# A change to a kernel

A Trainium2 kernel in raw Bass. Each change is traced through the code before it is run; then its result is given, and at the end why.

## The inputs

From the reference program:

~~~python
kernel_name = 'mk_hybrid_d1_jaxref_r4_0a09bd'
~~~

The reference program's inputs, by name, type and shape:

~~~text
L0_attn_a_sequence: float32 [1, 4096, 256]
L0_attn_a_A: float32 [256, 16]
L0_attn_a_W_B: float32 [16, 256]
L0_attn_a_b_B: float32 [16]
L0_attn_a_W_C: float32 [16, 256]
L0_attn_a_b_C: float32 [16]
L0_attn_a_W_Delta: float32 [1, 256]
L0_attn_a_b_Delta: float32 [1]
L0_attn_a_bias_Delta: float32 [1]
L0_attn_b_Wq: float32 [256, 256]
L0_attn_b_bq: float32 [256]
L0_attn_b_Wk: float32 [256, 256]
L0_attn_b_bk: float32 [256]
L0_attn_b_Wv: float32 [256, 256]
L0_attn_b_bv: float32 [256]
L0_attn_b_Wo: float32 [256, 256]
L0_attn_b_bo: float32 [256]
L0_ffn_theta: float32 [256, 256]
L0_ffn_phi: float32 [256, 256]
L0_ffn_theta_noise: float32 [256, 256]
L0_ffn_phi_noise: float32 [256, 256]
~~~

## The kernel

This version passes the check below. Parts that the changes do not touch are left out, as marked.

~~~python
from contextlib import ExitStack
import numpy as np
import concourse.bass as bass
from concourse import mybir
F32 = mybir.dt.float32
BF16 = mybir.dt.bfloat16
ACT = mybir.ActivationFunctionType
ALU = mybir.AluOpType
AXX = mybir.AxisListType.X
P = 128
S = 4096
D = 256
DH = D // P
NT = S // P
TPC = 4
CH = TPC * P
NC = S // CH
NS = 16
CPT = P // NS
# ... lines 20 to 24 left out
H = 16
DK = D // H
EPS = 1e-5
NPART = 3
Q_SLOTS = (0, 0, 0, 1, 1, 2)
# ... lines 30 to 59 left out
def make_sems(nc, ctx, stage, names):
    return [ctx.enter_context(nc.semaphore(f"{stage}_{n}")) for n in names.split()]
def looped(eng, n, body):
    with eng.Fori(0, n - 1) as i:
        body(i, True)
    body(n - 1, False)
def later(n):
    return not isinstance(n, int) or n > 0
def ends_apart(eng, n, body):
    body(0, True, False)
    with eng.Fori(1, n - 1) as i:
        body(i, False, False)
    body(n - 1, False, True)
# ... lines 73 to 79 left out
        last = nc.vector.bn_aggr(mem.mv[:, t, :], mem.six[:, t, :])
    last.then_inc(done, 1)
def norm_tiles(nc, mem, chunk, done):
    for k in range(TPC):
        t = chunk * TPC + k
        last = nc.vector.tensor_scalar(mem.xn[:, k, :], mem.x[:, t, :], mem.mv[:, t, 0:1],
                                       mem.rstd[:, t, 0:1], ALU.subtract, ALU.mult)
    last.then_inc(done, 1)
def transpose_chunk(nc, out, src, ident):
    for h in range(DH):
        for k in range(TPC):
            last = nc.tensor.transpose(out[:, h, k * P:(k + 1) * P], src[:, k, h * P:(h + 1) * P], ident[:])
    return last
def norm_and_project(nc, mem, io):
    with ExitStack() as ctx:
        def sb(name, shape, dt):
            return ctx.enter_context(nc.sbuf_tensor(name, shape, dt))
# ... lines 97 to 100 left out
        xnt = sb("np_xnt", [P, DH, CH], F32)
        rest = sb("np_rest", [P, DH, CH], F32)
        soft = sb("np_soft", [P, S], F32)
        std = sb("np_std", [P, NT, 1], F32)
        tp = ctx.enter_context(nc.psum_tensor("np_tp", [P, DH, CH], F32))
# ... lines 106 to 110 left out
        x_loaded = make_sems(nc, ctx, "np", "x0 x1 x2 x3")
        with nc.Block() as block:
# ... lines 113 to 146 left out
            def _(dve):
# ... lines 148 to 167 left out
                def chunk(i, more):
                    dve.wait_ge(t_ready, i + 1)
                    if more:
                        norm_tiles(nc, mem, i + 1, xn_ready)
                    dve.wait_ge(mid_ready, i + 1)
                    nc.vector.tensor_tensor(mem.xp[:, 2, :, bass.ts(i, CH)], rest[:], mem.xp[:, 1, :, bass.ts(i, CH)],
                                            ALU.subtract).then_inc(lo_ready, 1)
                    dve.wait_ge(proj_ready, i + 1)
                    for n, dst in enumerate((mem.b_rep, mem.c_rep, mem.delta)):
                        last = nc.vector.tensor_scalar(dst[:, bass.ts(i, CH)], pb[:, n, :], bias[:, n:n + 1], None,
                                                       ALU.add)
                    last.then_inc(proj_read, 1)
# ... lines 180 to 186 left out
            def _(act):
# ... lines 188 to 191 left out
                with act.Fori(0, NC) as i:
# ... lines 193 to 196 left out
                    nc.scalar.activation(mem.xp[:, 0, :, bass.ts(i, CH)], xnt[:], ACT.Copy).then_inc(hi_ready, 1)
                    act.wait_ge(rest_ready, i + 1)
                    nc.scalar.activation(mem.xp[:, 1, :, bass.ts(i, CH)], rest[:], ACT.Copy).then_inc(mid_ready, 1)
# ... lines 200 to 204 left out
            def _(pe):
                pe.wait_ge(consts, 1)
                pe.wait_ge(loaded, 48)
                pe.wait_ge(xn_ready, 1)
                transpose_chunk(nc, tp, mem.xn, mem.ident).then_inc(t_ready, 1)
                def chunk(i, more):
                    pe.wait_ge(xnt_ready, i + 1)
                    for n in range(3):
                        for h in range(DH):
                            last = nc.tensor.matmul(pb[:, n, :], w_bcd[:, h, n, :], xnt[:, h, :],
                                                    start=(h == 0), stop=(h == DH - 1))
                    last.then_inc(proj_ready, 1)
                    if more:
                        pe.wait_ge(xn_ready, i + 2)
                        pe.wait_ge(proj_read, i + 1)
                        transpose_chunk(nc, tp, mem.xn, mem.ident).then_inc(t_ready, 1)
                looped(pe, NC, chunk)
def selective_scan(nc, mem):
    with ExitStack() as ctx:
        def sb(name, shape, dt):
            return ctx.enter_context(nc.sbuf_tensor(name, shape, dt))
# ... lines 226 to 234 left out
        (xr_ready, w_done, decay_ready, u_done, scan_done, carry_saved, hc_done, y_done, y_copied, y_turned,
         x_added, act_passed, pool_passed) = make_sems(
            nc, ctx, "ss", "xr w decay u scan carry hc y ycopied yturned xadded actpassed poolpassed")
        with nc.Block() as block:
            @block.tensor
            def _(pe):
# ... lines 241 to 255 left out
                def chunk(c, first, last_chunk):
# ... lines 257 to 280 left out
            def _(act):
                act.sem_inc(scan_done, 2)
                act.sem_inc(y_turned, 1)
                def copy_y(k):
                    act.wait_ge(y_done, k * NJH + 2)
                    act.wait_ge(y_turned, k)
                    nc.scalar.activation(ysb[:], yb[:], ACT.Copy).then_inc(y_copied, 1)
                def chunk(c, first, last_chunk):
                    for j in range(NJ):
                        wait_apart(act, scan_done, c * NJ + j + 1, act_passed)
                        nc.scalar.activation(decay[:, j % 2, :], mem.delta[:, bass.ts(c, SC)], ACT.Exp,
                                             scale=mem.a_scale[:, j:j + 1]).then_inc(decay_ready, 1)
                        if j % NJH == 2 and not (first and j < NJH):
                            copy_y(c * DH + j // NJH)
# ... lines 295 to 297 left out
            def _(dve):
                dve.sem_inc(w_done, 2)
                dve.sem_inc(x_added, 1)
                def add_y(k, tile, half):
                    dve.wait_ge(y_turned, k + 1)
                    xs = mem.x[:, bass.ds(tile, TPS), half * P:(half + 1) * P]
                    nc.vector.tensor_tensor(xs, ty[:], xs, ALU.add).then_inc(x_added, 1)
                def times_b(c, j, n):
                    dve.wait_ge(xr_ready, n + 1)
                    nc.vector.tensor_tensor(w[:, j % 2, :], xr[:, j % 2, :], mem.b_rep[:, bass.ts(c, SC)],
                                            ALU.mult).then_inc(w_done, 1)
                def chunk(c, first, last_chunk):
                    for j in range(NJ):
# ... lines 311 to 313 left out
                        nc.vector.scalar_tensor_tensor(u[:, b, :], decay[:, b, :], -1.0, w[:, b, :], ALU.add,
                                                       ALU.mult).then_inc(u_done, 1)
# ... lines 316 to 322 left out
                        nc.vector.tensor_tensor_scan(st[:, b, :], decay[:, b, :], u[:, b, :], mem.carry[:, j:j + 1],
                                                     ALU.mult, ALU.add).then_inc(scan_done, 1)
# ... lines 325 to 333 left out
            def _(pool):
                pool.sem_inc(carry_saved, NJ)
                pool.sem_inc(hc_done, 2)
                pool.sem_inc(y_done, 2)
                def chunk(c, first, last_chunk):
                    for j in range(NJ):
                        n, b = c * NJ + j, j % 2
                        wait_apart(pool, scan_done, n + 3, pool_passed)
                        nc.gpsimd.tensor_copy(mem.carry[:, j:j + 1], st[:, b, SC - 1:SC]).then_inc(carry_saved, 1)
                        wait_apart(pool, y_done, n + 1, pool_passed)
                        nc.gpsimd.tensor_tensor(hc[:, b, :], st[:, b, :], mem.c_rep[:, bass.ts(c, SC)],
                                                ALU.mult).then_inc(hc_done, 1)
                ends_apart(pool, NSC, chunk)
def ffn_weights(nc, mem, io):
    with ExitStack() as ctx:
        def sb(name, shape, dt):
            return ctx.enter_context(nc.sbuf_tensor(name, shape, dt))
        ang = sb("angle", [P, DH, 2, D], F32)
        noise = sb("angle_noise", [P, DH, 2, D], F32)
        turns = sb("angle_turns", [P, DH, 2, D], F32)
        loaded, step, ready = make_sems(nc, ctx, "fw", "loaded step ready")
        with nc.Block() as block:
            @block.sync
            def _(sp):
                for n, (w, e) in enumerate(((io.theta, io.theta_noise), (io.phi, io.phi_noise))):
                    sp.dma_start(ang[:, :, n, :], w.rearrange("(h p) o -> p h o", p=P)).then_inc(loaded, 16)
                    sp.dma_start(noise[:, :, n, :], e.rearrange("(h p) o -> p h o", p=P)).then_inc(loaded, 16)
            @block.vector
            def _(dve):
                steps = Chain(dve, step)
                dve.wait_ge(loaded, 64)
# ... lines 365 to 372 left out
                nc.vector.tensor_scalar(ang[:], ang[:], PI_IN, -PI_IN, ALU.min, ALU.max).then_inc(ready, 1)
# ... lines 374 to 377 left out
def ffn(nc, mem, stage, out=None):
    with ExitStack() as ctx:
        def sb(name, shape):
            return ctx.enter_context(nc.sbuf_tensor(f"{stage}_{name}", shape, F32))
        UT = 2
        NU = NT // UT
        xn = sb("xn", [P, 2, UT, D])
        xnt = sb("xnt", [P, 2, DH, UT * P])
        sq = sb("sq", [P, 2, UT, 2, D])
        amp = sb("amp", [P, 2, UT, D])
        std = sb("std", [P, NT, 1])
        tp = ctx.enter_context(nc.psum_tensor(f"{stage}_tp", [P, 2, DH, UT * P], F32))
        ri = ctx.enter_context(nc.psum_tensor(f"{stage}_ri", [P, 2, UT, 2, D], F32))
        (std_ready, rstd_ready, xn_ready, t_ready, xnt_ready, ri_ready, sq_ready, sum_ready, amp_ready, x_ready,
         stats_done, stored, dve_passed) = make_sems(
            nc, ctx, stage, "std rstd xn t xnt ri sq sum amp x stats stored passed")
        with nc.Block() as block:
            @block.scalar
            def _(act):
                act.wait_ge(stats_done, 1)
                nc.scalar.activation(std[:], mem.mv[:, :, 1:2], ACT.Sqrt, bias=mem.eps[:, 0:1]).then_inc(std_ready, 1)
                def copy_turned(u, b):
                    act.wait_ge(t_ready, u + 1)
                    if later(u - 1):
                        act.wait_ge(ri_ready, u - 1)
                    nc.scalar.activation(xnt[:, b], tp[:, b], ACT.Copy).then_inc(xnt_ready, 1)
# ... lines 404 to 408 left out
                def pair(i, first, last_pair):
                    for b in range(2):
                        u = 2 * i + b
                        if not (last_pair and b == 1):
                            copy_turned(u + 1, 1 - b)
                        if not (first and b == 0):
                            roots(u - 1, 1 - b)
                        act.wait_ge(ri_ready, u + 1)
                        if later(u - 1):
                            act.wait_ge(amp_ready, u - 1)
                        nc.scalar.activation(sq[:, b], ri[:, b], ACT.Square).then_inc(sq_ready, 1)
# ... lines 420 to 423 left out
            def _(dve):
                def normalise(u, b):
                    if later(u - 1):
                        dve.wait_ge(t_ready, u - 1)
                    for k in range(UT):
                        t = u * UT + k
                        last = nc.vector.tensor_scalar(xn[:, b, k, :], mem.x[:, t, :], mem.mv[:, t, 0:1],
                                                       mem.rstd[:, t, 0:1], ALU.subtract, ALU.mult)
                    last.then_inc(xn_ready, 1)
                def add_amp(u, b):
                    dve.wait_ge(amp_ready, u + 1)
                    xs = mem.x[:, bass.ts(u, UT), :]
                    nc.vector.tensor_tensor(xs, xs, amp[:, b], ALU.add).then_inc(x_ready, 1)
                def stats(u):
# ... lines 438 to 441 left out
                def pair(i, first, last_pair):
                    for b in range(2):
                        u = 2 * i + b
                        if not last_pair:
                            normalise(u + 2, b)
                        if not (first and b == 0):
                            add_amp(u - 1, 1 - b)
                        dve.wait_ge(sq_ready, u + 1)
                        nc.vector.tensor_tensor(sq[:, b, :, 0, :], sq[:, b, :, 0, :], sq[:, b, :, 1, :],
                                                ALU.add).then_inc(sum_ready, 1)
                        if not (first and b == 0):
                            stats(u - 1)
                aggregate_stats(nc, mem, stats_done)
                dve.wait_ge(std_ready, 1)
                nc.vector.reciprocal(mem.rstd[:], std[:]).then_inc(rstd_ready, 1)
                dve.wait_ge(rstd_ready, 1)
# ... lines 458 to 463 left out
            def _(pe):
                def turn(u, b):
                    pe.wait_ge(xn_ready, u + 1)
                    if later(u - 1):
                        pe.wait_ge(xnt_ready, u - 1)
                    for h in range(DH):
                        for k in range(UT):
                            last = nc.tensor.transpose(tp[:, b, h, k * P:(k + 1) * P], xn[:, b, k, h * P:(h + 1) * P],
                                                       mem.ident[:])
                    last.then_inc(t_ready, 1)
                def pair(i, first, last_pair):
                    for b in range(2):
                        u = 2 * i + b
                        pe.wait_ge(xnt_ready, u + 1)
                        if later(u - 1):
                            pe.wait_ge(sq_ready, u - 1)
                        for k in range(UT):
                            for h in range(DH):
                                last = nc.tensor.matmul(ri[:, b, k, :, :], xnt[:, b, h, k * P:(k + 1) * P],
                                                        mem.w_ffn[:, h, :], start=(h == 0), stop=(h == DH - 1))
                        last.then_inc(ri_ready, 1)
                        if not last_pair:
                            turn(u + 2, b)
                turn(0, 0)
                turn(1, 1)
                ends_apart(pe, NU // 2, pair)
            if out is not None:
                @block.sync
                def _(sp):
                    ov = out.rearrange("a (t p) d -> (a p) t d", p=P)
                    with sp.Fori(0, NC) as i:
                        sp.wait_ge(x_ready, 2 * i + 2)
                        sp.dma_start(ov[:, bass.ts(i, TPC), :], mem.x[:, bass.ts(i, TPC), :]).then_inc(stored, 16)
                    sp.wait_ge(stored, 16 * NC)
def attention_project(nc, mem, io):
# ... lines 499 to 628 stand in the diff
            return ctx.enter_context(nc.sbuf_tensor(name, shape, dt))
        q_rows = sb("q_rows", [P, 2, S], BF16)
        k_rows = sb("k_rows", [P, 2, S], BF16)
        v_ones = sb("v_ones", [P, 2, NKT, VW], F32)
        prob = sb("prob", [P, PBUF, QH], F32)
        acc_sb = sb("acc_sb", [P, 2, CH], F32)
        part_max = sb("part_max", [P, QT, NC], F32)
        neg_max = sb("neg_max", [P, QT], F32)
        neg_rest = sb("neg_rest", [P, QT], F32)
        neg_parts = sb("neg_parts", [P, NPART, NT], BF16)
        max_rows = sb("max_rows", [NPART * NT, P], BF16)
        sc = ctx.enter_context(nc.psum_tensor("scores", [P, SB, CH], F32))
        acc = ctx.enter_context(nc.psum_tensor("acc", [P, CH], F32))
        mx = ctx.enter_context(nc.psum_tensor("max_scores", [P, 2, 2, CH], F32))
        (rows_loaded, ones_set, v_ready, max_ready, max_read, neg_ready, max_copied, max_moved, passed,
         s_ready, exp_done, pv_done, acc_read, split_step, stored0, stored1) = make_sems(
# ... lines 645 to 651 stand in the diff
            return (2 * h + half) * SLOTS + m + (1 if m >= TURN_AT else 0)
        def pair_bank(h, half, m):
            if isinstance(h, int) and (h, half) == (0, 0):
                return (m + 1) % 2
            return (half * SLOTS + m + (1 if m >= TURN_AT else 0)) % 2
        def turn_slot(h, half, last):
            return (2 * h + half + 1) * SLOTS + (0 if last else TURN_AT)
        def turned(half, last):
            bank = ((half + 1) * SLOTS + (0 if last else TURN_AT)) % 2
            return mx[:, bank, 0, :].bitcast(BF16)[0:NPART * NT, 0:P]
        def heads(eng, body):
            body(0, 0, True, False)
            with eng.Fori(0, (H - 2) // 2) as pair:
                body(2 * pair + 1, 1, False, False)
                body(2 * pair + 2, 0, False, False)
            body(H - 1, 1, False, True)
        with nc.Block() as block:
            @block.sync
            def _(sp):
# ... lines 671 to 678 stand in the diff
                        sp.dma_start(mem.att_t[bass.ds(h * DK, DK), half * QH + j * CH:half * QH + (j + 1) * CH],
                                     acc_sb[32 * j:32 * j + DK, half, :]).then_inc(stored[half], 16)
                    sp.dma_start(mem.sums[bass.ds(h * NC + half * 4, 4), :],
                                 acc_sb[DK:DK + 97:32, half, :]).then_inc(stored[half], 16)
                def move_max(h, half, par):
                    sp.wait_ge(max_copied, 2 * h + half + 1)
                    for n in range(NPART):
                        sp.dma_start(q_rows[KR + n:KR + n + 1, par, half * QH:(half + 1) * QH]
                                     .rearrange("o (t q) -> o t q", q=P),
                                     max_rows[n * NT + half * QT:n * NT + (half + 1) * QT, :]).then_inc(max_moved, 16)
                def head(h, par, first, last):
                    if not last:
                        if first:
                            sp.wait_ge(max_ready, 2)
                        else:
                            sp.wait_ge(s_ready, h * (4 * STEPS))
                        load(h + 1, 1 - par)
                    if not first:
                        store(h - 1, 1)
                    move_max(h, 1, par)
                    store(h, 0)
                    if not last:
                        move_max(h + 1, 0, 1 - par)
                load(0, 0)
                move_max(0, 0, 0)
                heads(sp, head)
                store(H - 1, 1)
                for s in stored:
                    sp.wait_ge(s, 16 * 5 * H)
            @block.gpsimd
            def _(pool):
# ... lines 710 to 715 left out
                def copy_v(h, par):
                    nc.gpsimd.tensor_copy(v_ones[:, par, :, 0:DK], mem.v[:, :, bass.ds(h * DK, DK)]).then_inc(v_ready, 1)
                copy_v(0, 0)
                copy_v(1, 1)
                with pool.Fori(0, (H - 2) // 2) as pair:
                    for par in range(2):
                        pool.wait_ge(pv_done, (2 * pair + par + 1) * STEPS)
                        copy_v(2 * pair + 2 + par, par)
            @block.tensor
            def _(pe):
                def max_unit(h, half, par, n):
                    t, c = n // NC, n % NC
                    if n == 0 and half == 0:
                        pe.wait_ge(rows_loaded, (h + 1) * LOAD)
# ... lines 730 to 755 left out
                def scores(h, par, t, j):
                    half, kt, n = t // NKT, t % NKT, 4 * t + j
                    if kt == 0 and j == 0:
                        pe.wait_ge(max_moved, (2 * h + half + 1) * 16 * NPART)
# ... lines 760 to 764 left out
                    nc.tensor.matmul(sc[:, n % SB, :], k_rows[0:KM, par, kt * P:(kt + 1) * P],
                                     q_rows[0:KM, par, q0:q0 + CH], start=True, stop=True).then_inc(s_ready, 1)
                def weigh(h, par, t):
                    half, kt = t // NKT, t % NKT
                    if t == 0:
                        pe.wait_ge(v_ready, h + 1)
# ... lines 771 to 792 left out
                pe.sem_inc(max_ready, 1)
# ... lines 794 to 805 left out
            def _(act):
                def copy_block(h, half):
                    act.wait_ge(pv_done, h * STEPS + (half + 1) * NKT)
                    if later(h):
                        act.wait_ge(stored[half], h * (16 * 5))
                    nc.scalar.activation(acc_sb[:, half, :], acc[:], ACT.Copy).then_inc(acc_read, 1)
# ... lines 812 to 827 left out
            def _(dve):
# ... lines 829 to 834 left out
                def split_max(h, half):
# ... lines 836 to 842 left out
                    nc.vector.tensor_tensor(neg_parts[:, 2, cols], neg_rest[:], neg_parts[:, 1, cols],
                                            ALU.subtract).then_inc(neg_ready, 1)
                def copy_turned(h, half, last=False):
                    if later(2 * h + half):
                        dve.wait_ge(max_moved, (2 * h + half) * (16 * NPART))
                    dve.wait_ge(max_ready, turn_slot(h, half, last) + 1)
                    copy = nc.vector.tensor_copy(max_rows[:], turned(half, last))
                    copy.then_inc(max_copied, 1)
                    dve.wait_ge(max_copied, 2 * h + half + 1)
                    dve.sem_inc(max_read, 1)
# ... lines 853 to 863 left out
                dve.sem_inc(max_read, 1)
# ... lines 865 to 871 left out
def attention_output(nc, mem, io):
    with ExitStack() as ctx:
        def sb(name, shape, dt):
            return ctx.enter_context(nc.sbuf_tensor(name, shape, dt))
# ... lines 876 to 884 left out
        (loaded, sums_loaded, one_hot, bias_added, recip_ready, rows_ready, att_ready, o_ready, x_ready,
         dve_passed) = make_sems(
            nc, ctx, "ao", "loaded sumsloaded onehot bias recip rows att o x passed")
        att_loaded = make_sems(nc, ctx, "ao", " ".join(f"att{i}" for i in range(NC)))
        with nc.Block() as block:
            @block.sync
            def _(sp):
                sp.dma_start(sums[:], mem.sums).then_inc(sums_loaded, 16)
                for i in range(NC):
                    sp.dma_start(att[:, :, i * CH:(i + 1) * CH],
                                 mem.att_t[:, i * CH:(i + 1) * CH].rearrange("(h p) t -> p h t", p=P)).then_inc(att_loaded[i], 16)
                    if i == 0:
                        sp.dma_start(w_o[:], io.w_o.rearrange("(h p) o -> p h o", p=P)).then_inc(loaded, 16)
                        sp.dma_start(b_o[:, 0, :], io.b_o).then_inc(loaded, 16)
            @block.gpsimd
            def _(pool):
# ... lines 901 to 906 left out
                pool.wait_ge(loaded, 32)
                with pool.Fori(0, NC) as i:
                    xs = mem.x[:, bass.ts(i, TPC), :]
                    nc.gpsimd.tensor_tensor(xs, xs, b_o[:].to_broadcast([P, TPC, D]), ALU.add).then_inc(bias_added, 1)
            @block.tensor
            def _(pe):
                def rows(i):
# ... lines 914 to 921 left out
                pe.wait_ge(loaded, 32)
# ... lines 923 to 934 left out
            def _(dve):
                def normalise(i):
                    dve.wait_ge(att_loaded[i], 16)
                    dve.wait_ge(rows_ready, i + 1)
                    if i >= 2:
                        dve.wait_ge(o_ready, i - 1)
                    nc.vector.tensor_tensor(att_n[:, i % 2], bc[:, i % 2], att[:, :, i * CH:(i + 1) * CH],
                                            ALU.mult).then_inc(att_ready, 1)
# ... lines 943 to 945 left out
                for i in range(NC):
                    if i < NC - 1:
                        normalise(i + 1)
                    dve.wait_ge(bias_added, i + 1)
                    dve.wait_ge(o_ready, i + 1)
                    xs = mem.x[:, i * TPC:(i + 1) * TPC, :]
                    nc.vector.tensor_tensor(xs, ob[:, i % 2], xs, ALU.add).then_inc(x_ready, 1)
                    dve.wait_ge(x_ready, i + 1)
                    for k in range(TPC):
                        layer_stats(nc, mem, i * TPC + k)
def hybrid_kernel(nc, io, out):
    with ExitStack() as ctx:
        def sb(name, shape, dt, where=ctx):
            return where.enter_context(nc.sbuf_tensor(name, shape, dt))
        mem = Mem()
        mem.x = sb("x_res", [P, NT, D], F32)
        mem.xn = sb("xn", [P, TPC, D], F32)
        mem.six = sb("bn_six", [P, NT, 6], F32)
        mem.mv = sb("mean_var", [P, NT, 2], F32)
        mem.rstd = sb("rstd", [P, NT, 1], F32)
        mem.ident = sb("ident", [P, P], F32)
        mem.ident_b = sb("ident_b", [P, P], BF16)
        mem.eps = sb("eps", [P, 1], F32)
        mem.w_ffn = sb("w_ffn", [P, DH, 2 * D], F32)
        with ExitStack() as scan:
            mem.xp = sb("x_parts", [P, NPART, DH, S], BF16, scan)
            mem.b_rep = sb("b_rep", [P, S], F32, scan)
            mem.c_rep = sb("c_rep", [P, S], F32, scan)
            mem.delta = sb("delta", [P, S], F32, scan)
            mem.a_scale = sb("a_scale", [P, NJ], F32, scan)
            mem.spread = sb("spread", [P, NJH, P], BF16, scan)
            mem.gather = sb("gather", [P, NJ, 32], F32, scan)
            mem.carry = sb("carry", [P, NJ], F32, scan)
            norm_and_project(nc, mem, io)
# ... lines 980 to 986 stand in the diff
        mem.att_t = nc.dram_tensor("att_t", [D, S], F32, kind="Internal").ap()
        mem.sums = nc.dram_tensor("att_sums", [H * NC, CH], F32, kind="Internal").ap()
        attention(nc, mem)
        attn.close()
        attention_output(nc, mem, io)
        ffn(nc, mem, "f2", out)
# ... lines 993 to 1007 stand in the diff
        "a_tiles": a["attn_a_A"].reshape(NJ, P).T,
        "w_bcd": np.stack([by_state(a["attn_a_W_B"]), by_state(a["attn_a_W_C"]),
                           np.tile(a["attn_a_W_Delta"].T, (1, P))], axis=1),
        "bias_bcd": np.stack([np.tile(a["attn_a_b_B"], CPT), np.tile(a["attn_a_b_C"], CPT),
# ... lines 1012 to 1019 stand in the diff
        "trig": rope_tables(),
    }
    nc = bacc.Bacc("TRN2", target_bir_lowering=False, num_devices=1)
    io = Mem()
    arrays = {f"in_{name}": np.ascontiguousarray(value) for name, value in arrays.items()}
    for name, value in arrays.items():
        io.__dict__[name.removeprefix("in_")] = nc.dram_tensor(name, value.shape, F32, kind="ExternalInput").ap()
    out = nc.dram_tensor("out", (1, S, D), F32, kind="ExternalOutput").ap()
    hybrid_kernel(nc, io, out)
    r = run_bass_kernel_spmd(nc, [arrays], core_ids=[0])
    return r.results[0]["out"]
~~~

## The check

Each version is built for the chip and then run in the instruction-level simulator with its race detector on. The run must end, and the outputs must be finite and agree with the reference within bounds. A version can fail by a data race, a semaphore race, a deadlock, NaN or inf, wrong values, a read of memory that it has not written, or a refusal by the build. The simulator fills memory that was never written with NaN and refuses most reads of bytes that still belong to an earlier tile.

## Change 1, to the kernel above

~~~diff
--- before.py
+++ after.py
@@ -499,130 +499,183 @@
     with ExitStack() as ctx:
         def sb(name, shape, dt):
             return ctx.enter_context(nc.sbuf_tensor(name, shape, dt))
-        w_qk = sb("w_qk", [P, 2, 2, DH, D], F32)
+        NU = 2 * DH
+        HP = P // 2
+        w_qk = sb("w_qk", [P, 2, DH, D], F32)
         b_qk = sb("b_qk", [P, 2, 2, DH], F32)
         w_v = sb("w_v", [P, DH, D], F32)
         b_v = sb("b_v", [P, D], F32)
         trig = sb("rope_trig", [P, 2, S], F32)
-        xnt = sb("ap_xnt", [P, DH, CH], F32)
+        xn = sb("ap_xn", [P, 2, TPC, D], F32)
+        xnt = sb("ap_xnt", [P, 2, DH, CH], F32)
         std = sb("ap_std", [P, NT, 1], F32)
-        term = sb("rope_terms", [P, 2, 2, CH], F32)
-        roped = sb("roped", [P, 2, CH], F32)
-        rest = sb("roped_rest", [P, 2, CH], F32)
-        parts = sb("roped_parts", [P, 2, NPART, CH], BF16)
+        swapped = sb("swapped", [P, NU, CH], F32)
+        term = sb("rope_terms", [P, NU, 2, CH], F32)
+        roped = sb("roped", [P, NU, CH], F32)
+        rest = sb("roped_rest", [P, NU, CH], F32)
+        parts = sb("roped_parts", [P, NU, NPART, CH], BF16)
         tp = ctx.enter_context(nc.psum_tensor("ap_tp", [P, DH, CH], F32))
         vb = ctx.enter_context(nc.psum_tensor("ap_v", [P, TPC, D], F32))
-        qb = ctx.enter_context(nc.psum_tensor("ap_qk", [P, 2, 2, CH], F32))
-        (loaded, trig_loaded, std_ready, rstd_ready, xn_ready, t_ready, xnt_ready, v_ready, v_read, qk_ready, terms,
-         roped_ready, hi_ready, rest_ready, mid_ready, lo_ready, stored0, stored1, stats_done) = make_sems(
-            nc, ctx, "ap", "loaded trig std rstd xn t xnt v vread qk terms roped hi rest mid lo stored0 stored1 stats")
-        stored = (stored0, stored1)
-        NU = 2 * DH
+        qb = ctx.enter_context(nc.psum_tensor("ap_qk", [P, NU, CH], F32))
+        (loaded, trig_loaded, std_ready, rstd_ready, xn_ready, t_ready, xnt_ready, v_ready, v_read, qk_ready,
+         swap_ready, terms, roped_ready, hi_ready, rest_ready, mid_ready, lo_ready, stats_done) = make_sems(
+            nc, ctx, "ap", "loaded trig std rstd xn t xnt v vread qk swap terms roped hi rest mid lo stats")
+        stored = make_sems(nc, ctx, "ap", "stored0 stored1 stored2 stored3")
         with nc.Block() as block:
             @block.sync
             def _(sp):
                 sp.dma_start(w_v[:], io.w_v.rearrange("(h p) o -> p h o", p=P)).then_inc(loaded, 16)
                 sp.dma_start(b_v[:], io.b_v).then_inc(loaded, 16)
                 for a in range(2):
-                    for r in range(2):
-                        sp.dma_start(w_qk[:, a, r], io.w_qk[a, r].rearrange("(h p) o -> p h o", p=P)).then_inc(loaded, 16)
+                    sp.dma_start(w_qk[:, a], io.w_qk[a].rearrange("(h p) o -> p h o", p=P)).then_inc(loaded, 16)
                 sp.dma_start(b_qk[:], io.b_qk).then_inc(loaded, 16)
                 sp.dma_start(trig[:], io.trig.rearrange("r p t -> p r t")).then_inc(trig_loaded, 16)
                 with sp.Fori(0, NC) as i:
                     for n in range(NU):
                         a, h = n // DH, n % DH
                         sp.wait_ge(lo_ready, i * NU + n + 1)
-                        sp.dma_start(mem.qk_parts[a, :, h * P:(h + 1) * P, bass.ts(i, CH)].rearrange("s p t -> p s t"),
-                                     parts[:, n % 2]).then_inc(stored[n % 2], 16)
+                        for s in range(2):
+                            sp.dma_start(
+                                mem.qk_parts[a, :, s, h * HP:(h + 1) * HP, bass.ts(i, CH)].rearrange("s p t -> p s t"),
+                                parts[s * HP:(s + 1) * HP, n]).then_inc(stored[n], 16)
                 for s in stored:
-                    sp.wait_ge(s, 16 * (NC * NU // 2 + 1))
+                    sp.wait_ge(s, 32 * NC)
             @block.scalar
             def _(act):
                 act.wait_ge(stats_done, 1)
                 nc.scalar.activation(std[:], mem.mv[:, :, 1:2], ACT.Sqrt, bias=mem.eps[:, 0:1]).then_inc(std_ready, 1)
-                act.sem_inc(v_read, 1)
-                act.sem_inc(stored0, 16)
-                act.sem_inc(stored1, 16)
-                with act.Fori(0, NC) as i:
+                def copy_turned(i, b):
                     act.wait_ge(t_ready, i + 1)
-                    nc.scalar.activation(xnt[:], tp[:], ACT.Copy).then_inc(xnt_ready, 1)
-                    for n in range(NU):
-                        g, b = i * NU + n, n % 2
-                        act.wait_ge(roped_ready, g + 1)
-                        act.wait_ge(stored[b], (i * DH + n // 2 + 1) * 16)
-                        nc.scalar.activation(parts[:, b, 0], roped[:, b], ACT.Copy).then_inc(hi_ready, 1)
-                        act.wait_ge(rest_ready, g + 1)
-                        nc.scalar.activation(parts[:, b, 1], rest[:, b], ACT.Copy).then_inc(mid_ready, 1)
+                    if later(i - 1):
+                        act.wait_ge(qk_ready, (i - 1) * NU)
+                    nc.scalar.activation(xnt[:, b], tp[:], ACT.Copy).then_inc(xnt_ready, 1)
+                def high(g, n):
+                    act.wait_ge(roped_ready, g + 1)
+                    if later(g - NU + 1):
+                        act.wait_ge(stored[n], (g - n) * (32 // NU))
+                    nc.scalar.activation(parts[:, n, 0], roped[:, n], ACT.Copy).then_inc(hi_ready, 1)
+                def middle(g, n):
+                    act.wait_ge(rest_ready, g + 1)
+                    nc.scalar.activation(parts[:, n, 1], rest[:, n], ACT.Copy).then_inc(mid_ready, 1)
+                def pair(p, first, last_pair):
+                    for b in range(2):
+                        i = 2 * p + b
+                        for n in range(NU):
+                            g = i * NU + n
+                            act.wait_ge(qk_ready, g + 1)
+                            if later(g - NU + 1):
+                                act.wait_ge(terms, g - NU + 1)
+                            nc.scalar.activation(swapped[0:HP, n], qb[HP:P, n], ACT.Copy)
+                            nc.scalar.activation(swapped[HP:P, n], qb[0:HP, n], ACT.Copy).then_inc(swap_ready, 1)
+                            if later(g):
+                                high(g - 1, (n - 1) % NU)
+                            if later(g - 1):
+                                middle(g - 2, (n - 2) % NU)
+                            if n == 1 and not (last_pair and b == 1):
+                                copy_turned(i + 1, 1 - b)
+                copy_turned(0, 0)
+                ends_apart(act, NC // 2, pair)
+                high(NC * NU - 1, NU - 1)
+                middle(NC * NU - 2, NU - 2)
+                middle(NC * NU - 1, NU - 1)
             @block.gpsimd
             def _(pool):
-                with pool.Fori(0, NC) as i:
+                def what_hi_leaves(g, n):
+                    pool.wait_ge(hi_ready, g + 1)
+                    if later(g - NU + 1):
+                        pool.wait_ge(lo_ready, g - NU + 1)
+                    nc.gpsimd.tensor_tensor(rest[:, n], roped[:, n], parts[:, n, 0],
+                                            ALU.subtract).then_inc(rest_ready, 1)
+                def chunk(i, first, last_chunk):
                     for n in range(NU):
-                        g, b = i * NU + n, n % 2
-                        pool.wait_ge(terms, g + 3)
-                        nc.gpsimd.tensor_tensor(roped[:, b], term[:, b, 0], term[:, b, 1], ALU.add).then_inc(roped_ready, 1)
-                        pool.wait_ge(hi_ready, g + 1)
-                        nc.gpsimd.tensor_tensor(rest[:, b], roped[:, b], parts[:, b, 0],
-                                                ALU.subtract).then_inc(rest_ready, 1)
+                        g = i * NU + n
+                        pool.wait_ge(terms, g + 1)
+                        if later(g - NU + 1):
+                            pool.wait_ge(rest_ready, g - NU + 1)
+                        nc.gpsimd.tensor_tensor(roped[:, n], term[:, n, 0], term[:, n, 1],
+                                                ALU.add).then_inc(roped_ready, 1)
+                        if later(g):
+                            what_hi_leaves(g - 1, (n - 1) % NU)
+                ends_apart(pool, NC, chunk)
+                what_hi_leaves(NC * NU - 1, NU - 1)
             @block.vector
             def _(dve):
-                dve.sem_inc(terms, 2)
+                def normalise(i, b):
+                    if later(i - 1):
+                        dve.wait_ge(t_ready, i - 1)
+                    for k in range(TPC):
+                        t = i * TPC + k
+                        last = nc.vector.tensor_scalar(xn[:, b, k, :], mem.x[:, t, :], mem.mv[:, t, 0:1],
+                                                       mem.rstd[:, t, 0:1], ALU.subtract, ALU.mult)
+                    last.then_inc(xn_ready, 1)
+                def low(g, n):
+                    dve.wait_ge(mid_ready, g + 1)
+                    nc.vector.tensor_tensor(parts[:, n, 2], rest[:, n], parts[:, n, 1], ALU.subtract).then_inc(lo_ready, 1)
+                def pair(p, first, last_pair):
+                    for b in range(2):
+                        i = 2 * p + b
+                        if not last_pair:
+                            normalise(i + 2, b)
+                        dve.wait_ge(v_ready, i + 1)
+                        for k in range(TPC):
+                            last = nc.vector.tensor_tensor(mem.v[:, i * TPC + k, :], vb[:, k, :], b_v[:], ALU.add)
+                        last.then_inc(v_read, 1)
+                        for n in range(NU):
+                            a, h, g = n // DH, n % DH, i * NU + n
+                            dve.wait_ge(swap_ready, g + 1)
+                            if later(g - NU + 1):
+                                dve.wait_ge(roped_ready, g - NU + 1)
+                            nc.vector.scalar_tensor_tensor(term[:, n, 0], qb[:, n], b_qk[:, 0, a, h:h + 1],
+                                                           trig[:, 0, bass.ts(i, CH)], ALU.add, ALU.mult)
+                            nc.vector.scalar_tensor_tensor(term[:, n, 1], swapped[:, n], b_qk[:, 1, a, h:h + 1],
+                                                           trig[:, 1, bass.ts(i, CH)], ALU.add,
+                                                           ALU.mult).then_inc(terms, 1)
+                            if later(g - 1):
+                                low(g - 2, (n - 2) % NU)
                 aggregate_stats(nc, mem, stats_done)
                 dve.wait_ge(std_ready, 1)
                 nc.vector.reciprocal(mem.rstd[:], std[:]).then_inc(rstd_ready, 1)
                 dve.wait_ge(rstd_ready, 1)
-                norm_tiles(nc, mem, 0, xn_ready)
-                dve.wait_ge(loaded, 112)
+                normalise(0, 0)
+                normalise(1, 1)
+                dve.wait_ge(loaded, 80)
                 dve.wait_ge(trig_loaded, 16)
-                def low(g, b):
-                    dve.wait_ge(mid_ready, g + 1)
-                    nc.vector.tensor_tensor(parts[:, b, 2], rest[:, b], parts[:, b, 1], ALU.subtract).then_inc(lo_ready, 1)
-                def chunk(i, more):
-                    if more:
-                        dve.wait_ge(t_ready, i + 1)
-                        norm_tiles(nc, mem, i + 1, xn_ready)
-                    dve.wait_ge(v_ready, i + 1)
-                    for k in range(TPC):
-                        last = nc.vector.tensor_tensor(mem.v[:, i * TPC + k, :], vb[:, k, :], b_v[:], ALU.add)
-                    last.then_inc(v_read, 1)
-                    for n in range(NU):
-                        a, h, g, b = n // DH, n % DH, i * NU + n, n % 2
-                        dve.wait_ge(qk_ready, g + 1)
-                        if n >= 2:
-                            dve.wait_ge(roped_ready, g - 1)
-                        for r in range(2):
-                            last = nc.vector.scalar_tensor_tensor(
-                                term[:, b, r], qb[:, b, r], b_qk[:, a, r, h:h + 1], trig[:, r, bass.ts(i, CH)],
-                                ALU.add, ALU.mult)
-                        last.then_inc(terms, 1)
-                        if n:
-                            low(g - 1, 1 - b)
-                    low(i * NU + NU - 1, (NU - 1) % 2)
-                looped(dve, NC, chunk)
+                ends_apart(dve, NC // 2, pair)
+                low(NC * NU - 2, NU - 2)
+                low(NC * NU - 1, NU - 1)
             @block.tensor
             def _(pe):
-                pe.wait_ge(xn_ready, 1)
-                transpose_chunk(nc, tp, mem.xn, mem.ident).then_inc(t_ready, 1)
-                pe.wait_ge(loaded, 112)
-                def chunk(i, more):
-                    pe.wait_ge(xnt_ready, i + 1)
-                    pe.wait_ge(v_read, i + 1)
-                    for k in range(TPC):
-                        for h in range(DH):
-                            last = nc.tensor.matmul(vb[:, k, :], xnt[:, h, k * P:(k + 1) * P], w_v[:, h, :],
-                                                    start=(h == 0), stop=(h == DH - 1))
-                    last.then_inc(v_ready, 1)
-                    for n in range(NU):
-                        a, half, b = n // DH, n % DH, n % 2
-                        pe.wait_ge(terms, i * NU + n + 1)
-                        for r in range(2):
+                def turn(i, b):
+                    pe.wait_ge(xn_ready, i + 1)
+                    for h in range(DH):
+                        for k in range(TPC):
+                            last = nc.tensor.transpose(tp[:, h, k * P:(k + 1) * P], xn[:, b, k, h * P:(h + 1) * P],
+                                                       mem.ident[:])
+                    last.then_inc(t_ready, 1)
+                def pair(p, first, last_pair):
+                    for b in range(2):
+                        i = 2 * p + b
+                        pe.wait_ge(xnt_ready, i + 1)
+                        if later(i):
+                            pe.wait_ge(v_read, i)
+                        for k in range(TPC):
                             for h in range(DH):
-                                last = nc.tensor.matmul(qb[:, b, r, :], w_qk[:, a, r, h, half * P:(half + 1) * P],
-                                                        xnt[:, h, :], start=(h == 0), stop=(h == DH - 1))
-                        last.then_inc(qk_ready, 1)
-                    if more:
-                        pe.wait_ge(xn_ready, i + 2)
-                        transpose_chunk(nc, tp, mem.xn, mem.ident).then_inc(t_ready, 1)
-                looped(pe, NC, chunk)
+                                last = nc.tensor.matmul(vb[:, k, :], xnt[:, b, h, k * P:(k + 1) * P], w_v[:, h, :],
+                                                        start=(h == 0), stop=(h == DH - 1))
+                        last.then_inc(v_ready, 1)
+                        for n in range(NU):
+                            a, half, g = n // DH, n % DH, i * NU + n
+                            if later(g - NU + 1):
+                                pe.wait_ge(terms, g - NU + 1)
+                            for h in range(DH):
+                                last = nc.tensor.matmul(qb[:, n, :], w_qk[:, a, h, half * P:(half + 1) * P],
+                                                        xnt[:, b, h, :], start=(h == 0), stop=(h == DH - 1))
+                            last.then_inc(qk_ready, 1)
+                            if n == 0 and not (last_pair and b == 1):
+                                turn(i + 1, 1 - b)
+                turn(0, 0)
+                pe.wait_ge(loaded, 80)
+                ends_apart(pe, NC // 2, pair)
 def attention(nc, mem):
     with ExitStack() as ctx:
         def sb(name, shape, dt):
@@ -645,7 +698,7 @@
             nc, ctx, "at", "rows ones v maxready maxread neg maxcopied maxmoved passed s exp pv accread "
             "split stored0 stored1")
         stored = (stored0, stored1)
-        LOAD = 16 * 2 * len(Q_SLOTS)
+        LOAD = 16 * 2 * 2 * len(Q_SLOTS)
         def pair_slot(h, half, m):
             if isinstance(h, int) and (h, half) == (0, 0):
                 return m + 1
@@ -671,8 +724,10 @@
                 def load(h, par):
                     for rows, which, slots in ((q_rows, 0, Q_SLOTS), (k_rows, 1, K_SLOTS)):
                         for n, part in enumerate(slots):
-                            sp.dma_start(rows[n * DK:(n + 1) * DK, par, :],
-                                         mem.qk_parts[which, part, bass.ds(h * DK, DK), :]).then_inc(rows_loaded, 16)
+                            for s in range(2):
+                                sp.dma_start(rows[n * DK + s * DK // 2:n * DK + (s + 1) * DK // 2, par, :],
+                                             mem.qk_parts[which, part, s, bass.ds(h * (DK // 2), DK // 2), :]
+                                             ).then_inc(rows_loaded, 16)
                 def store(h, half):
                     wait_apart(sp, acc_read, 2 * h + half + 1, passed)
                     for j in range(4):
@@ -980,7 +1035,7 @@
             selective_scan(nc, mem)
         ffn_weights(nc, mem, io)
         ffn(nc, mem, "f1")
-        mem.qk_parts = nc.dram_tensor("qk_parts", [2, NPART, D, S], BF16, kind="Internal").ap()
+        mem.qk_parts = nc.dram_tensor("qk_parts", [2, NPART, 2, D // 2, S], BF16, kind="Internal").ap()
         attn = ExitStack()
         mem.v = sb("v_all", [P, NKT, D], F32, attn)
         attention_project(nc, mem, io)
@@ -993,15 +1048,15 @@
 def rope_tables():
     freq = (1.0 / np.float32(10000.0) ** (np.arange(0, DK, 2, dtype=np.float32) / np.float32(DK))).astype(np.float32)
     ang = (np.arange(S, dtype=np.float32)[None, :] * freq[:, None]).astype(np.float32)
-    cos, sin = np.cos(ang), np.sin(ang)
-    return np.stack([np.tile(np.concatenate([cos, cos]), (P // DK, 1)),
-                     np.tile(np.concatenate([-sin, sin]), (P // DK, 1))]).astype(np.float32)
+    cos, sin = np.tile(np.cos(ang), (P // DK, 1)), np.tile(np.sin(ang), (P // DK, 1))
+    return np.stack([np.concatenate([cos, cos]), np.concatenate([-sin, sin])]).astype(np.float32)
 def kernel(**inputs):
     import concourse.bacc as bacc
     from concourse.bass_utils import run_bass_kernel_spmd
     a = {n.removeprefix("L0_"): np.asarray(v) for n, v in inputs.items()}
-    heads = lambda w: w.reshape(*w.shape[:-1], H, 2, DK // 2)
-    swap = lambda w: heads(w)[..., ::-1, :].reshape(w.shape)
+    halves = lambda w: w.reshape(*w.shape[:-1], DH, P // DK, 2, DK // 2).swapaxes(-3, -2)
+    by_halves = lambda w: halves(w).reshape(w.shape)
+    swap = lambda w: halves(w)[..., ::-1, :, :].reshape(w.shape)
     by_state = lambda w: np.tile(w.T, (1, CPT))
     arrays = {
         "x": a["attn_a_sequence"],
@@ -1012,8 +1067,8 @@
                               np.tile(a["attn_a_b_Delta"], P), np.tile(a["attn_a_bias_Delta"], P)], axis=1),
         "theta": a["ffn_theta"], "theta_noise": a["ffn_theta_noise"],
         "phi": a["ffn_phi"], "phi_noise": a["ffn_phi_noise"],
-        "w_qk": np.stack([np.stack([w, swap(w)]) for w in (a["attn_b_Wq"], a["attn_b_Wk"])]),
-        "b_qk": np.stack([np.stack([b, swap(b)]) for b in (a["attn_b_bq"], a["attn_b_bk"])])
+        "w_qk": np.stack([by_halves(w) for w in (a["attn_b_Wq"], a["attn_b_Wk"])]),
+        "b_qk": np.stack([np.stack([order(b) for b in (a["attn_b_bq"], a["attn_b_bk"])]) for order in (by_halves, swap)])
         .reshape(2, 2, DH, P).transpose(3, 0, 1, 2),
         "w_v": a["attn_b_Wv"], "b_v": np.tile(a["attn_b_bv"], (P, 1)),
         "w_o": a["attn_b_Wo"], "b_o": np.tile(a["attn_b_bo"], (P, 1)),
~~~

### Trace

**Step 1. The hunks in order.**
- Hunk 1, allocations: `w_qk` loses its swapped copy. New are `xn` (2 slots) and `swapped`. `xnt` gets 2 slots; `term`, `roped`, `rest`, `parts` get NU=4 slots. `qb` becomes `[P, NU, CH]`. `swap_ready` and four `stored` semaphores appear.
- Hunk 1, engines: SP stores in two partition halves; ACT makes `swapped` from `qb` and runs `high`/`middle` staggered; Pool, DVE and PE are re-pipelined, and the initial `sem_inc` credits go.
- Hunks 2 and 3: `LOAD` doubles; `load` issues two 8-row DMAs per slot.
- Hunk 4: `qk_parts` becomes `[2, NPART, 2, 128, S]`.
- Hunks 5 and 6: tables, weights and biases are reordered by halves.

**Step 2. Space.** PSUM: `tp` 2 banks, `vb` 2, `qb` 4×2 KiB = 4; exactly 8, as before. SBUF of the stage: `w_qk` 4096, `trig` 32768, `xn` 8192, `xnt` 8192, `swapped` 8192, `term` 16384, `roped` 8192, `rest` 8192, `parts` 12288, small ones about 3.2 KB, so near 110 KB. Outer tensors with `mem.x` and `mem.v` at 32768 each come to about 76 KB. Near 181 KiB, against about 208 usable: it fits.

**Step 3. New operands.** `nc.scalar.activation(swapped[0:HP, n], qb[HP:P, n], ACT.Copy)` reads PSUM partitions 64–127 and writes SBUF 0–63; the twin does the opposite. Both use dim 0 only, with starts 0 and 64. Each output covers 512 fp32, one bank of input. DVE's `scalar_tensor_tensor` has one PSUM input (`qb`) or two SBUF inputs that both start in partition 0. Pool touches only SBUF. DMA takes `parts[s*HP:(s+1)*HP, n]`, shape [64,3,512], onto a DRAM view [64,3,512]. All legal in form.

**Step 4. Load counts.** `loaded`: `w_v`, `b_v`, two `w_qk`, `b_qk` = 5×16 = 80, matching both waits. The semaphore tuple has 18 names and the string 18 words.

**Step 5. Is the single `tp` overwritten too early?** `turn(i+1)` comes after `pe.wait_ge(xnt_ready, i + 1)`, and `xnt_ready` = i+1 means `copy_turned(i)` has read `tp`. Safe. `xn` slot b: `normalise(i+2, b)` waits `t_ready >= i+1`, so turn i has finished. At i=0 it waits 1, at i=5 it waits 6; `last_pair` skips 8 and 9. `xnt` slot 1-b: `copy_turned(i+1)` waits `qk_ready >= i*4`, so chunk i-1's matmuls, V ones included because PE completes matmuls in order, are over.

**Step 6. `qb` banks.** PE writes bank n at g after `terms >= g-3`, meaning DVE finished g-4. DVE began g-4 only after `swap_ready >= g-3`, so both ACT reads are complete too. Within one g, ACT reads after `qk_ready >= g+1` and DVE reads after `swap_ready >= g+1`. Can ACT and DVE meet in one bank? The increment sits on the second activation, and the Trainium skill's PSUM page describes the ScalarE queue as strict FIFO with engine-attached increments firing on completion; the first read precedes it. No collision. `vb`: PE waits `v_read >= i`, DVE waits `v_ready >= i+1`.

**Step 7. Slots of the rounding chain, at g=4, n=0.**
- `swapped[0]`: ACT waits `terms >= 1`; DVE's read for g=0 is done.
- `term[0]`: DVE waits `roped_ready >= 1`.
- `roped[0]`: Pool waits `rest_ready >= 1`. That subtraction itself waited `hi_ready >= 1`, so ACT's read is included.
- `rest[0]`: Pool waits `lo_ready >= 1`, which follows `mid_ready >= 1`, so both readers are done.
- `parts[0]`: `high` waits `stored[0] >= 4*8 = 32`, two DMAs of 16.

A middle trip, i=2, n=0: `high(7, 3)` waits `stored[3] >= (7-3)*8 = 32`, chunk 0's stores. Last: `high(31, 3)` waits 28*8 = 224 = 7 chunks. Can a partial count of different DMAs satisfy these? Chunk i's stores wait `lo_ready`, which lies behind this very `high`, so nothing beyond 32*i can have been added. The final wait 32*8 = 256 equals all increments. Pool's reread of `roped` in `what_hi_leaves` follows `hi_ready`, itself behind `roped_ready`, so same-core order is not relied on.

**Step 8. Does the staggering deadlock?** ACT at g: swap needs `qk_ready` g+1 and `terms` g-3; `high(g-1)` needs `roped` g-1, which needs DVE's terms for g-1, which needs swap g-1. `middle(g-2)` needs Pool's rest g-2, issued after roped g-1. DVE at g issues terms g before `low(g-2)`, which needs `middle(g-2)`, located after swap g and `high(g-1)`. All dependencies point back. `high(g-1)` needs stores of g-5, hence `low(g-5)`, issued by DVE after terms g-3, with no need of ACT past g-3.

Chunk boundary: PE needs `xnt_ready` i+2, from `copy_turned(i+1)` at ACT n=1, which needs `turn(i+1)` issued after PE's n=0; `turn` needs `xn_ready` i+2, and `normalise(i+1)` ran at the start of chunk i-1 (or in the preamble). DVE's `v_ready` i+1 needs that copy and `v_read` i, both earlier. It closes.

**Step 9. Tails.** The loops end with ACT at `high(30)` and `middle(29)`; afterwards come `high(31)`, `middle(30)`, `middle(31)`. Pool adds `what_hi_leaves(31)`. DVE adds `low(30)`, `low(31)`. Totals of `rest_ready`, `mid_ready`, `lo_ready` reach 32; SP's last wait is 7*4+3+1 = 32. The removed credits were paired with waits that are now guarded by `later`, and g=3 gives `later(0)` false.

**Step 10. Does the new order give the same numbers?** `halves` turns 256 columns into (block, half, head, idx), so partition = half*64 + head*8 + idx. Swapping partitions 0–63 with 64–127 is exactly the half swap. Tables: `np.tile(cos, (8,1))` gives head*8+idx rows; concatenation gives cos/cos and -sin/sin by half. Bias: axis 0 is (`by_halves`, `swap`), axis 1 is q/k; the transpose gives `[P, order, a, DH]`, matching `b_qk[:, 0, a, h:h + 1]` and `b_qk[:, 1, ...]`. The bias on `swapped` is the swapped bias, correct.

**Step 11. Reading it back.** Block h rows h*64..h*64+63 in half s; head = 8*block + j lies at head*8, which `bass.ds(h * (DK // 2), DK // 2)` selects. Destination `n*16 + s*16//2` = n*16 + 8s restores the original order. DMAs per head: 2 tensors × 6 slots × 2 = 24, and `LOAD` = 384 = 24*16, provided `K_SLOTS` has six entries as the old formula implied; its definition is left out. The wait `(h + 1) * LOAD` scales along with it, and overwrite protection in `head` is unchanged.

**Step 12. Forecast.** No fault was found. The riskiest access is ACT's cross-half read of `qb` into `swapped`, closed by PE's and ACT's `wait_ge(terms, g - NU + 1)` and DVE's `wait_ge(swap_ready, g + 1)`. Remaining doubt concerns unseen helper lines and builder limits on loop expressions. The version is expected to pass.

Verdict before the run: it passes the check (chance of passing: 84 in 100).

### Result

The version passed the check.

## Why change 1 passed

A near version failed with a data race:

~~~text
PsumBankConflict: PSUM bank conflict (core 0): DVE READ(ap_qk) and the earlier Activation READ(ap_qk) both use PSUM bank 4, partitions 0-31, and nothing orders them: the earlier instruction is Activation instruction #217 and engine DVE is only synchronized with Activation instructions through #215.
Prior Instruction I-4357 : ACT Activation out=[dt.float32@swapped_set+131072:[[2048, 64], [1, 512]]] in=[dt.float32@ap_qk_set:[[2048, 64], [1, 512]], 0, 1, 0] func=ActivationFunctionType.Copy  update:S[ap_swap]++1
[cut]
~~~

From that version to this one:

~~~diff
--- before.py
+++ after.py
@@ -623,10 +623,9 @@
                         for n in range(NU):
                             a, h, g = n // DH, n % DH, i * NU + n
-                            dve.wait_ge(qk_ready, g + 1)
+                            dve.wait_ge(swap_ready, g + 1)
                             if later(g - NU + 1):
                                 dve.wait_ge(roped_ready, g - NU + 1)
                             nc.vector.scalar_tensor_tensor(term[:, n, 0], qb[:, n], b_qk[:, 0, a, h:h + 1],
                                                            trig[:, 0, bass.ts(i, CH)], ALU.add, ALU.mult)
-                            dve.wait_ge(swap_ready, g + 1)
                             nc.vector.scalar_tensor_tensor(term[:, n, 1], swapped[:, n], b_qk[:, 1, a, h:h + 1],
                                                            trig[:, 1, bass.ts(i, CH)], ALU.add,
~~~

The easiest place to break is `qb`, which ACT and DVE both read. ACT reads each bank twice, as `qb[HP:P, n]` and `qb[0:HP, n]`. DVE then reads all of `qb[:, n]` for `term[:, n, 0]`.

The rule is in the PSUM skill page: two engines may not access one bank and 32-partition quadrant at once, reads against reads included. The message applies the same rule. `dve.wait_ge(swap_ready, g + 1)` keeps it here: the increment sits on ACT's second copy, and the skill calls ScalarE's queue strict FIFO, so both reads are over.

The near version waited for `qk_ready`, and for `roped_ready` of the group four back, before the `qb` read and put the `swap_ready` wait after it. `qk_ready` orders PE before both readers but not the readers against each other. The message names a DVE read of `ap_qk` and the earlier ACT read, bank 4, partitions 0-31, with DVE synchronized only through #215 and the conflicting copy at #217. Its output offset 131072 is 64 × 2048, so it is the copy into `swapped[HP:P, n]`. The DVE instruction is cut off, but the `term[:, n, 0]` one is the only DVE read of `qb`.

PE's rewrite is held by `terms`, which DVE raises after `swap_ready`. By the skill, the near version's overlap would raise `PSUM_COLLISION` on a chip (not run).

The trace in hindsight. The forecast was right. Step 6 decided it, asking whether ACT and DVE can meet in one bank and closing on the `swap_ready` wait.

Step 8 has one false clause: "DVE's `v_ready` i+1 needs that copy", where the copy named is `copy_turned(i+1)`. PE's chunk i waits `xnt_ready` i+1, so it needs `copy_turned(i)`; the absence of a cycle still holds.

Recounted and correct: 80 for `loaded`, 18 names in the semaphore tuple, 8 banks, 224 and 256 for `stored`, 384 for `LOAD`.

Step 11 rested on left-out `K_SLOTS`; the pass settles that, and the doubt about helpers and loop expressions, for the simulator.

To carry over. When a new ScalarE read is added to a PSUM bank that VectorE also reads, check that one reader waits for the other's completion; a shared wait on the matmul does not order two readers.
